# A change to a kernel

A Trainium2 kernel in raw Bass. Each change is traced through the code before it is run; then its result is given, and at the end why.

## The inputs

From the reference program:

~~~python
kernel_name = 'mk_perceiver_d1_seqx_r2_0635d6'
~~~

The reference program's inputs, by name, type and shape:

~~~text
x: float32 [32, 32, 1024]
ctx_512: float32 [32, 257, 256]
L0_xattn_Wq: float32 [1024, 1024]
L0_xattn_Wkv_expand: float32 [2048, 256]
L0_xattn_Wout: float32 [1024, 1024]
L0_attn_nu_log: float32 [128]
L0_attn_theta_log: float32 [128]
L0_attn_B_re: float32 [128, 1024]
L0_attn_B_im: float32 [128, 1024]
L0_attn_C_re: float32 [1024, 128]
L0_attn_C_im: float32 [1024, 128]
L0_attn_D: float32 [1024]
L0_ffn_in_gamma: float32 [1024]
L0_ffn_in_beta: float32 [1024]
L0_ffn_agg_w: float32 [1024, 1024]
L0_ffn_agg_b: float32 [1024]
L0_ffn_pn_gamma: float32 [1024]
L0_ffn_pn_beta: float32 [1024]
L0_ffn_d1_w: float32 [1024, 4096]
L0_ffn_d1_b: float32 [4096]
L0_ffn_d2_w: float32 [4096, 1024]
L0_ffn_d2_b: float32 [1024]
L0_ffn_bc_w: float32 [1024, 1024]
L0_ffn_bc_b: float32 [1024]
L0_ffn_gate_w: float32 [1024, 1024]
L0_ffn_gate_b: float32 [1024]
L0_ffn_out_gamma: float32 [1024]
L0_ffn_out_beta: float32 [1024]
~~~

## The kernel

This version passes the check below. Parts that the changes do not touch are left out, as marked.

~~~python
from contextlib import ExitStack
import concourse.bass as bass
from concourse import mybir
F32 = mybir.dt.float32
I32 = mybir.dt.int32
ALU = mybir.AluOpType
ACT = mybir.ActivationFunctionType
AX = mybir.AxisListType
P = 128
BANK = 512
TWO_PI = 6.283185307179586
MASKED = -1.0e38
LN_EPS = 1e-5
FFN_EPS = 1e-6
class Count:
    def __init__(self, sem):
        self.sem, self.n, self.term = sem, 0, 0
    def one(self, instruction, by=1):
        instruction.then_inc(self.sem, by)
        self.n += by
        return self.term + self.n
    def enter(self, turn, per_turn):
        self.start, self.per_turn, self.term = self.n, per_turn, turn * per_turn
    def leave(self, turns):
        assert self.n - self.start == self.per_turn, (self.n - self.start, self.per_turn)
        self.n, self.term = self.start + turns * self.per_turn, 0
def build(nc, x, ctx_512, Wq, Wkv, Wout, nu_log, theta_log, B_re, B_im, C_re, C_im, Dskip,
          in_gamma, in_beta, agg_w, agg_b, pn_gamma, pn_beta, d1_w, d1_b, d2_w, d2_b,
          bc_w, bc_b, gate_w, gate_b, out_gamma, out_beta, out):
    NB, SQ, D = x.shape
    L = ctx_512.shape[2]
    HEADS = 16
    HD = D // HEADS
    KD, KL = D // P, L // P
    BT = P // SQ
    G = NB // BT
    NST = nu_log.shape[0]
    HID = d1_w.shape[1]
    NJ = 4
    W4 = D // NJ
    H4 = HID // NJ
    STEPS = 4
# ... lines 43 to 46 left out
    with ExitStack() as ctx:
        mem = ctx.enter_context(nc.sbuf_tensor("mem", [P, 53200], F32))
        ps = ctx.enter_context(nc.psum_tensor("ps", [P, 8 * BANK], F32))
        top = [0]
        def take(cols, at=None):
            lo = top[0] if at is None else at
            if at is None:
                top[0] += cols
            assert lo + cols <= 53200, lo + cols
            return mem[:, lo:lo + cols]
        def shaped(ap, **dims):
            return ap.rearrange("p (" + " ".join(dims) + ") -> p " + " ".join(dims), **dims)
        R_WQ = 0
        R_WKV = KD * D
        R_O = R_WKV + KL * 2 * D
        R_WO = R_O + G * D
        R_BC = R_WO + KD * D
        R_T = R_BC + 4 * D
# ... lines 65 to 79 left out
        R_U = top[0]
# ... lines 81 to 97 left out
        R_STATE = top[0]
        state = [shaped(take(2 * BT * 48), c=2, b=BT, t=48) for _ in range(2)]
        stmp = shaped(take(2 * P), c=2, b=BT, t=SQ)
        R_H = top[0]
        hT = shaped(take(2 * P), c=2, b=BT, t=SQ)
        R_SKIP = top[0]
        dskip = take(D)
        zst = take(D, R_U)
        zT = shaped(take(D, R_U + D), k=KD, t=P)
        hid = take(H4, R_U)
        hidT = shaped(take(H4, R_T + D), c=H4 // P, m=P)
        th = take(W4, R_U + 4 * D)
        thb = take(W4, R_U + 4 * D + W4)
        tn = take(W4, R_U + 4 * D + 2 * W4)
# ... lines 112 to 132 left out
        SLOT = 2 * D
# ... lines 134 to 137 left out
        RING, RES = len(ring), len(resident)
        EARLY = 6
        assert R_STATE + 2 * 2 * BT * 48 + 2 * P == R_U + 8 * D
        D1P = 2 * KD
        D2P = HID // P // 2
        PIECES = D1P + D2P
# ... lines 144 to 166 left out
        x2_d = nc.dram_tensor("x2_spill", [G, P, D], F32, kind="Internal").ap()
        gate_d = nc.dram_tensor("gate_spill", [G, P, D], F32, kind="Internal").ap()
        def bank(i, cols=BANK):
            return ps[:, i * BANK:i * BANK + cols]
        TA, TB = bank(0), bank(1)
        def sem(name):
            return ctx.enter_context(nc.semaphore(name))
# ... lines 174 to 188 left out
        a_full, a_free = sem("a_full"), sem("a_free")
# ... lines 190 to 210 left out
        gw_loaded = sem("gw_loaded")
        slot_in = [sem(f"slot_in{i}") for i in range(RING)]
        slot_used = sem("slot_used")
        res_in = sem("res_in")
# ... lines 215 to 221 left out
        g_full, g_read = sem("g_full"), sem("g_read")
        sig_ready = sem("sig_ready")
        x2_stored = sem("x2_stored")
        res_late = sem("res_late")
        th_loaded, zx_loaded = sem("th_loaded"), sem("zx_loaded")
        gate_stored = sem("gate_stored")
# ... lines 228 to 238 left out
        z_added, centred = sem("z_added"), sem("centred")
        block = ctx.enter_context(nc.Block())
        NA0 = NB0 = KD + 4
        PER_TILE = 3
        NB1 = NB0 + PER_TILE * G
        N_RING = PIECES - RES
        RESIDENT_Q = [1, 3, 5, 7, 9, 11, 15, 18, 20, 22, 24, 26, 29, 31]
        BC_DONE = 2 * (KD // 2) + STEPS * N_RING
        NB2 = NB1 + 2 * G
        AGG = KD // 2
        chunk_of = [(j, c) for j in range(NJ) for c in range(2)]
        def piece_source(q):
            if q < D1P:
                i, k = divmod(q, KD)
                return d1_w[k * P:(k + 1) * P, :].rearrange("p (j n) -> p j n", j=NJ)[:, :, i * BANK:(i + 1) * BANK]
            c, jp = divmod(q - D1P, 2)
            return d2_w.rearrange("(j c p) n -> p c j n", j=NJ, c=H4 // P)[:, c, 2 * jp:2 * jp + 2, :]
        def as_piece(slot, q):
            return shaped(slot, j=NJ, n=BANK) if q < D1P else shaped(slot, j=2, n=D)
        @block.sync
        def _(sp):
            def load_ctx(g):
                for j in range(BT):
                    sp.dma_start(ctx_in[32 * j:32 * j + SQ, :], ctx_512[g * BT + j, 0:SQ, :])\
                      .then_inc(ctx_loaded, 16)
            def load_prep(g):
                sp.dma_start(raw_wo, wo_t[g, :, :]).then_inc(wo_loaded, 16)
                for n, w in enumerate((C_re, C_im)):
                    sp.dma_start(raw_bc[:, n * P:(n + 1) * P], w[bass.ts(g, P), :]).then_inc(bc_loaded, 16)
                for n, w in enumerate((B_re, B_im)):
                    sp.dma_start(raw_bc[:, (2 + n) * P:(3 + n) * P], w[:, bass.ts(g, P)])\
                      .then_inc(bc_loaded, 16)
            sp.dma_start(x_in, x_t[0, :, :]).then_inc(x_loaded, 16)
            for n in range(KD + 4):
                s = n % 4
                if n >= 4:
                    sp.wait_ge(a_free, n - 3)
                    sp.wait_ge(b_free, n - 3)
                if n >= 4:
# ... lines 278 to 286 left out
            sp.dma_start(x_in, x_t[1, :, :]).then_inc(x_loaded, 16)
            sp.dma_start(dskip, Dskip[None, :].broadcast_to([P, D])).then_inc(dskip_loaded, 16)
            def next_tile(it):
                sp.wait_ge(a_free, NA0 + PER_TILE * it + PER_TILE)
                sp.wait_ge(b_free, NB0 + PER_TILE * it + PER_TILE)
                load_ctx(it + 1)
                load_prep(it + 1)
                sp.wait_ge(xn_ready, it + 2)
# ... lines 295 to 299 left out
            for name, w in (("in_g", in_gamma), ("in_b", in_beta), ("agg_b", agg_b), ("pn_g", pn_gamma),
                            ("pn_b", pn_beta), ("d2_b", d2_b), ("bc_b", bc_b)):
                for j in range(NJ):
                    sp.dma_start(packed[name][32 * j:32 * j + 32, :],
                                 w[None, j * W4:(j + 1) * W4].broadcast_to([32, W4])).then_inc(par_loaded, 16)
            bc_v = bc_w.rearrange("(n j p) d -> n p j d", j=2, p=P)
            def store_x2(g, x2=x2):
                sp.wait_ge(c_read, 2 * g + 3)
                sp.dma_start(x2_d[g, :, :], x2).then_inc(x2_stored, 16)
            def next_x(g):
                sp.wait_ge(y_read, 2 * g)
                sp.dma_start(x_in, x_t[g, :, :]).then_inc(x_loaded, 16)
            def load_resident(r):
                sp.dma_start(as_piece(resident[r], RESIDENT_Q[r]), piece_source(RESIDENT_Q[r])).then_inc(res_late, 16)
            next_x(1)
            d2_v = d2_w.rearrange("(j c p) n -> p c j n", j=NJ, c=H4 // P)
# ... lines 316 to 325 left out
            sp.wait_ge(y_full, 2 * G)
            sp.dma_start(gw, gate_w.rearrange("(k p) n -> p k n", p=P)).then_inc(gw_loaded, 16)
            last = x2_d.rearrange("g (b s) d -> (g b) s d", s=SQ)
            old = NB - 2 * BT
            sp.wait_ge(xd_ready, G)
            sp.wait_ge(x2_stored, 16 * (G - 2))
            for j in range(NJ):
                sp.dma_start(th[32 * j:32 * j + old, :], last[0:old, SQ - 1, j * W4:(j + 1) * W4])\
                  .then_inc(th_loaded, 16)
            sp.wait_ge(bu_full, G)
            load_resident(EARLY + 5)
            sp.dma_start(gate_bias, gate_b[None, :].broadcast_to([P, D])).then_inc(gbias_loaded, 16)
            for j in range(NJ):
                sp.dma_start(d1_bias[32 * j:32 * j + 32, :],
                             d1_b[None, j * H4:(j + 1) * H4].broadcast_to([32, H4])).then_inc(gbias_loaded, 16)
            for g, tile in ((G - 2, x2), (G - 1, x2_last)):
                sp.wait_ge(c_read, 2 * g + 3)
# ... lines 343 to 388 left out
            def then(instruction):
                pool.wait_ge(pool_chain, chain.one(instruction))
            def ones_where_zero(ap, base, pattern):
                return nc.gpsimd.affine_select(out=ap, in_=ap, compare_op=ALU.not_equal, fill=1.0, base=base,
                                               pattern=pattern, channel_multiplier=1)
# ... lines 394 to 408 left out
            def power_of(dst, src, exponent):
                return nc.gpsimd.tensor_tensor(dst, src, exponent, ALU.pow)
# ... lines 411 to 424 left out
            def load_o(g):
                nc.gpsimd.tensor_copy(o_st, o_all[:, g, :]).then_inc(ost_ready, 1)
            def residual(g, xd=xd):
                pool.wait_ge(var_ready, G + g + 1)
                power_of(rstd, veps, power).then_inc(rstd_ready, 1)
                if xd is not xd_last:
                    pool.wait_ge(c_read, 2 * g + 1)
                pool.wait_ge(x1n_ready, g + 1)
                nc.gpsimd.tensor_tensor(xd, x1n, dskip, ALU.mult).then_inc(xd_half, 1)
                pool.wait_ge(xd_half, g + 1)
                nc.gpsimd.tensor_tensor(xd, xd, x1, ALU.add).then_inc(xd_ready, 1)
# ... lines 436 to 463 left out
            def skipped(t):
                pool.wait_ge(tz_ready, t + 1)
                nc.gpsimd.tensor_tensor(x_back[:, t, :], x_back[:, t, :], t_beta, ALU.add).then_inc(skip_ready, 1)
# ... lines 467 to 477 left out
        def _(act):
            A = Count(a_free)
            qk, vv = Count(qk_evac), Count(v_evac)
            def copy(dst, src):
                return nc.scalar.activation(dst, src, ACT.Copy)
            def bank_a(dst, src=None):
                act.wait_ge(a_full, A.term + A.n + 1)
                A.one(copy(dst, shaped(TA, k=4, n=P) if src is None else src))
            act.dma_start(ssm[:, 0:1], nu_log[:, None]).then_inc(ssm_in, 16)
            act.dma_start(ssm[:, 1:2], theta_log[:, None]).then_inc(ssm_in, 16)
            act.wait_ge(ssm_in, 32)
            nc.scalar.activation(ssm[:, 2:4], ssm[:, 0:2], ACT.Exp).then_inc(ssm_act, 1)
# ... lines 490 to 502 left out
            def transposed(g):
                bank_a(xnT[:, 0:4, :])
                bank_a(ctxT, shaped(TA[:, 0:L], k=KL, n=P))
            def projected(g):
                for dst in (qT, kT):
                    for f in range(2):
                        act.wait_ge(qk_full, qk.term + qk.n + 1)
                        qk.one(copy(dst[:, 4 * f:4 * f + 4, :], shaped(bank(2 + f), c=4, t=P)))
                    if dst is qT:
                        bank_a(woT[:, 4:8, bass.ts(g, P)])
                for n in range(2):
                    act.wait_ge(v_full, vv.term + vv.n + 1)
                    vv.one(copy(v[:, n * BANK:(n + 1) * BANK], bank(4 + n)))
            def exponentials(g):
                act.wait_ge(shifted_ready, g + 1)
                nc.scalar.activation(probs, scores.rearrange("p h k -> p (h k)"), ACT.Exp,
                                     scale=float(HD) ** -0.5).then_inc(exp_ready, 1)
# ... lines 520 to 534 left out
            for r in range(EARLY):
                act.dma_start(as_piece(resident[r], RESIDENT_Q[r]), piece_source(RESIDENT_Q[r])).then_inc(res_in, 16)
            agg_v = agg_w.rearrange("(n j p) d -> n p j d", j=2, p=P)
            for m in range(1):
# ... lines 539 to 544 left out
            def bu(g):
                act.wait_ge(bu_full, g + 1)
                for c in range(2):
                    last = nc.scalar.activation(state[0][:, c, :, 16:16 + SQ],
                                                shaped(bank(6)[:, c * P:(c + 1) * P], b=BT, t=SQ),
                                                ACT.Copy, scale=gam)
                last.then_inc(bu_evac, 1)
# ... lines 552 to 565 left out
            def z_tile(dst, src, t):
                at = slice(t, t + 1) if isinstance(t, int) else bass.ds(t, 1)
                return nc.scalar.activation(dst, src, ACT.Identity, scale=zscale[:, at], bias=zshift[:, at])
            def z_load(t, transposed_before):
                act.wait_ge(b_full, transposed_before)
                act.dma_start(zst, x2_d[t, :, :]).then_inc(zx_loaded, 16)
            def z_norm(t):
                act.wait_ge(zx_loaded, 16 * t + 16)
                z_tile(zst, zst, t).then_inc(z_ready, 1)
            def gate_store(t):
                act.wait_ge(g_read, 2 * t + 4)
                act.dma_start(gate_d[t, :, :], gate_out).then_inc(gate_stored, 16)
            def before_hidden(step):
                bank_a(zT[:, 0:4, :])
                z_load(2 * step + 1, NB2 + 3 * step + 1)
                bank_a(tT, shaped(TA[:, 0:2 * P], c=2, m=P))
                z_norm(2 * step + 1)
                bank_a(zT[:, 0:4, :])
                gate_store(2 * step)
            def hidden(step, more):
                for i in range(2):
                    act.wait_ge(hsum_ready, 2 * step + i + 1)
                    part = hid[:, i * BANK:(i + 1) * BANK]
                    nc.scalar.activation(part, part, ACT.Gelu).then_inc(hid_ready, 1)
                bank_a(hidT[:, 0:4, :])
                if more:
                    z_load(2 * step + 2, NB2 + 3 * step + 3)
                    z_norm(2 * step + 2)
                gate_store(2 * step + 1)
            act.wait_ge(x2_stored, 16 * (G - 2))
            act.wait_ge(y_read, 2 * G)
            z_load(0, NB2)
            act.wait_ge(zshift_ready, 1)
            z_norm(0)
            bank_a(tT, shaped(TA[:, 0:2 * P], c=2, m=P))
            act.wait_ge(x2_stored, 16 * G)
            before_hidden(0)
            with act.Fori(0, STEPS - 1) as step:
                A.enter(step, 4)
                hidden(step, True)
                before_hidden(step + 1)
                A.leave(STEPS - 1)
            hidden(STEPS - 1, False)
            bank_a(tT, shaped(TA[:, 0:2 * P], c=2, m=P))
            def sigmoid_and_z(t):
                act.wait_ge(back_in[t % 2], 32 * (t // 2 + 1))
                nc.scalar.activation(gate_back[:, t, :], gate_back[:, t, :], ACT.Sigmoid).then_inc(sig_ready, 1)
                z_tile(t_z[t], x_back[:, t, :], t).then_inc(tz_ready, 1)
            act.wait_ge(g_read, 2 * G + 2)
            for t in range(G):
                sigmoid_and_z(t)
        @block.vector
        def _(dve):
            chain = Count(dve_chain)
            B = Count(b_free)
            def then(instruction):
                dve.wait_ge(dve_chain, chain.one(instruction))
            def bank_b(dst, src=None):
                dve.wait_ge(b_full, B.term + B.n + 1)
                B.one(nc.vector.tensor_copy(dst, shaped(TB, k=4, n=P) if src is None else src))
            def settled():
                dve.sem_inc(passed_dve, 1)
            def moments(src, eps):
                for i in range(2):
                    ins = nc.vector.bn_stats(s6[:, i, :], src[:, i * BANK:(i + 1) * BANK])
                    chain.one(ins) if i == 0 else then(ins)
                settled()
                then(nc.vector.bn_aggr(mv, s6))
                nc.vector.tensor_scalar_add(veps, mv[:, 1:2], eps).then_inc(var_ready, 1)
            def norm(dst, src, n):
                dve.wait_ge(rstd_ready, n + 1)
                return nc.vector.tensor_scalar(dst, src, mv[:, 0:1], rstd, ALU.subtract, ALU.mult)
            def layer_norm(g):
                dve.wait_ge(x_loaded, 16 * g + 16)
                moments(x_in, LN_EPS)
                norm(xn, x_in, g).then_inc(xn_ready, 1)
# ... lines 642 to 658 left out
            def powers():
# ... lines 660 to 663 left out
                then(ts(col[12], col[12], -1.0, 1.0, ALU.mult, ALU.add))
                ts(col[12], col[12], 0.0, None, ALU.max).then_inc(ssm_pool, 1)
                then(tt(apow[:, 0, 0:1], col[7], col[11], ALU.mult))
                then(tt(apow[:, 0, 1:2], col[7], col[8], ALU.mult))
# ... lines 668 to 688 left out
            def prepared_o(g):
                bank_b(woT[:, 0:4, bass.ts(g, P)])
            def prepared_bc(g):
                dve.wait_ge(b_full, B.term + B.n + 1)
                nc.vector.tensor_copy(cT[:, 0, bass.ts(g, P)], TB[:, 0:P])
                nc.vector.tensor_scalar_mul(cT[:, 1, bass.ts(g, P)], TB[:, P:2 * P], -1.0)
                B.one(nc.vector.tensor_copy(bT[:, :, g, :], shaped(TB[:, 2 * P:4 * P], c=2, n=P)))
            def softmax(g):
                dve.wait_ge(s_full, g + 1)
                mask = causal[:, None, :].broadcast_to([P, HEADS // 2, SQ])
                for e in range(2):
                    ins = tt(scores[:, e::2, :], shaped(bank(6 + e)[:, 0:BANK // 2], h=HEADS // 2, k=SQ), mask, ALU.add)
                    chain.one(ins) if e == 0 else ins.then_inc(s_read, 1)
                dve.wait_ge(s_read, g + 2)
                then(nc.vector.reduce_max(mx, scores, axis=AX.X))
# ... lines 704 to 712 left out
            def attention_out(g):
                for n in range(2):
                    dve.wait_ge(o_full, 2 * g + n + 1)
                    tt(o_all[:, g, n * BANK:(n + 1) * BANK], bank(4 + n), ri[:, 8 * n:8 * n + 8, None].broadcast_to([P, 8, HD]), ALU.mult)\
                        .then_inc(o_evac, 1)
# ... lines 718 to 725 left out
            def attend(it, more):
                bank_b(xnT[:, 4:8, :])
                softmax(it)
                prepared_o(it + 1)
                if more:
                    layer_norm(it + 2)
                attention_out(it)
                prepared_bc(it + 1)
# ... lines 734 to 739 left out
            softmax(G - 1)
            def residual(g, n, meanwhile=None):
                h = slice(n * BANK, (n + 1) * BANK)
                if n == 0:
# ... lines 744 to 754 left out
                then(nc.vector.bn_aggr(mv, s6))
                nc.vector.tensor_scalar_add(veps, mv[:, 1:2], LN_EPS).then_inc(var_ready, 1)
                if meanwhile:
                    meanwhile()
                norm(x1n, x1, G + g).then_inc(x1n_ready, 1)
            def recurrence(g, before=()):
                dve.wait_ge(bu_evac, g + 2)
                for l in range(5):
# ... lines 763 to 772 left out
                    ins = stt(to[:, 1], src[:, 0, :, old], b, stmp[:, 1], ALU.mult, ALU.add)
                    then(ins) if l < 4 else ins.then_inc(h_ready, 1)
            def add_states(g, first, more, xd=xd, at=4, x2=x2):
                dve.wait_ge(xd_ready, g + 1)
                if not first and x2 is not x2_last:
                    dve.wait_ge(x2_stored, 16 * g)
                for n in range(2):
                    h = slice(n * BANK, (n + 1) * BANK)
# ... lines 781 to 795 left out
            residual(0, 1, lambda: bank_b(oT[:, 4:8, :]))
            def turn(g, first, more):
                bank_b(x1nT[:, 4:8, :])
                dve.wait_ge(xd_ready, g)
                residual(g, 0)
                recurrence(g - 1)
                residual(g, 1)
                add_states(g - 1, first, more)
# ... lines 804 to 812 left out
            recurrence(G - 2, {1: lambda: bank_b(x1nT[:, 4:8, :])})
            recurrence(G - 1, {4: lambda: dve.wait_ge(c_full, 2 * G - 2)})
            add_states(G - 2, False, False)
            add_states(G - 1, False, False, xd_last, 2, x2_last)
            dve.wait_ge(dve_chain, chain.n)
            ts(vz, mvz[:, :, 1], LN_EPS, None, ALU.add).then_inc(zv_ready, 1)
            dve.wait_ge(zr_ready, 1)
            then(tt(zshift, mvz[:, :, 0], zscale, ALU.mult))
            ts(zshift, zshift, -1.0, None, ALU.mult).then_inc(zshift_ready, 1)
            st_n, p_n = Count(st_in), Count(p_read)
            def packed_norm(dst, src, eps, n, meanwhile=None):
                then(nc.vector.bn_stats(s6f, src))
                st_n.one(tt(s24, s6f[:, None, :].broadcast_to([P, NJ, 6]),
                            group_mask[:, :, None].broadcast_to([P, NJ, 6]), ALU.mult))
                if meanwhile:
                    meanwhile()
                dve.wait_ge(st_full, st_n.term + st_n.n)
                settled()
                then(nc.vector.bn_aggr(mv, bank(7)[:, 0:24]))
                nc.vector.tensor_scalar_add(veps, mv[:, 1:2], eps).then_inc(var_ready, 1)
                then(norm(dst, src, n))
            dve.wait_ge(par_loaded, 16 * 7 * NJ)
            dve.wait_ge(th_loaded, 48 * NJ)
            dve.wait_ge(const_ready, 2)
            packed_norm(tn, th, LN_EPS, 2 * G)
            packed_norm(thb, tn, FFN_EPS, 2 * G + 1)
            then(tt(thb, thb, packed["in_g"], ALU.mult))
            tt(tn, thb, packed["in_b"], ALU.add).then_inc(tn_ready, 1)
            dve.wait_ge(slot_used, AGG)
            then(tt(th, bank(6)[:, 0:W4], packed["agg_b"], ALU.add))
            dve.wait_ge(gbias_loaded, 16 * (1 + NJ))
            dve.wait_ge(x2_stored, 16 * G)
            dve.sem_inc(g_read, 2)
            dve.sem_inc(gate_stored, 16)
            def gate_sum(t, n):
                h = slice(n * BANK, (n + 1) * BANK)
                dve.wait_ge(g_full, 2 * t + n + 1)
                if n == 0:
                    dve.wait_ge(gate_stored, 16 * t + 16)
                tt(gate_out[:, h], bank(4 + n), gate_bias[:, h], ALU.add).then_inc(g_read, 1)
            def hidden_sum(step, i):
                h = slice(i * BANK, (i + 1) * BANK)
                dve.wait_ge(hp_full, 2 * step + i + 1)
                tt(hid[:, h], bank(2 + i), d1_bias[:, h], ALU.add).then_inc(hsum_ready, 1)
            with dve.Fori(0, STEPS) as step:
                B.enter(step, 3), chain.enter(step, 6), st_n.enter(step, 1)
                packed_norm(tn, th, FFN_EPS, step + 2 * G + 2, lambda: bank_b(zT[:, 4:8, :]))
                then(tt(tn, tn, packed["pn_g"], ALU.mult))
                tt(tn, tn, packed["pn_b"], ALU.add).then_inc(tn_ready, 1)
                then(tt(thb, th, packed["d2_b"], ALU.add))
                for i in range(2):
                    gate_sum(2 * step, i)
                bank_b(zT[:, 4:8, :])
                for i in range(2):
                    hidden_sum(step, i)
                bank_b(hidT[:, 4:8, :])
                for i in range(2):
                    gate_sum(2 * step + 1, i)
                dve.wait_ge(p_full, step + 1)
                then(tt(th, bank(6)[:, 0:W4], thb, ALU.add))
                B.leave(STEPS), chain.leave(STEPS), st_n.leave(STEPS)
            nc.vector.tensor_copy(tn, th).then_inc(tn_ready, 1)
            dve.wait_ge(slot_used, BC_DONE)
            dve.wait_ge(bzero, 1)
            for j in range(NJ):
                r = slice(32 * j, 32 * j + 32)
                last = tt(bcast[r, j, :], bank(6)[r, 0:W4], packed["bc_b"][r, :], ALU.add)
            last.then_inc(bc_ready, 1)
            def gated(t):
                dve.wait_ge(sig_ready, t + 1)
                for n in range(2):
                    h = slice(n * BANK, (n + 1) * BANK)
                    dve.wait_ge(bb_full, 2 * t + n + 1)
                    tt(gate_back[:, t, h], bank(2 + 2 * (t % 2) + n), gate_back[:, t, h], ALU.mult).then_inc(bb_read, 1)
            def finish(t):
                dve.wait_ge(rstd_ready, t + (2 * G + STEPS + 3))
                dve.wait_ge(skip_ready, t + 1)
                dve.wait_ge(centred, t + 1)
                stt(x_back[:, t, :], gate_back[:, t, :], t_rstd[t % 2], x_back[:, t, :], ALU.mult, ALU.add)\
                    .then_inc(fin_ready, 1)
            dve.wait_ge(tail_in, 32)
            gated(0)
            for t in range(G):
# ... lines 896 to 902 left out
                if t == 0:
                    dve.wait_ge(dve_chain, chain.n)
                else:
                    dve.wait_ge(z_added, t)
# ... lines 907 to 910 left out
                if t >= 2:
                    dve.wait_ge(fin_ready, t - 1)
                nc.vector.tensor_scalar_add(t_rstd[e], t_mv[e][:, 1:2], FFN_EPS).then_inc(var_ready, 1)
                stt(total, total, t_mv[e][:, 0:1], t_gamma, ALU.subtract, ALU.mult).then_inc(centred, 1)
                if t >= 1:
# ... lines 916 to 918 left out
        def _(pe):
            A, B = Count(a_full), Count(b_full)
            def four(fulls, free, dst, blocks):
                if not (isinstance(fulls.term, int) and fulls.term + fulls.n == 0):
                    pe.wait_ge(free, fulls.term + fulls.n)
                for i, b in enumerate(blocks):
                    last = nc.tensor.transpose(dst[:, i * P:(i + 1) * P], b, ident)
                fulls.one(last)
            def bank_a(*blocks):
                four(A, a_free, TA, blocks)
            def bank_b(*blocks):
                four(B, b_free, TB, blocks)
            def cols(ap, *ks):
                return [ap[:, k * P:(k + 1) * P] for k in ks]
            def product(dst, lhsTs, rhss):
                for k, (l, r) in enumerate(zip(lhsTs, rhss)):
                    last = nc.tensor.matmul(dst, l, r, start=(k == 0), stop=(k == len(lhsTs) - 1))
                return last
# ... lines 937 to 948 left out
            def transposes(g):
                pe.wait_ge(xn_ready, g + 1)
                bank_a(*cols(xn, 0, 1, 2, 3))
                bank_b(*cols(xn, 4, 5, 6, 7))
                pe.wait_ge(ctx_loaded, 16 * BT * g + 16 * BT)
                bank_a(*cols(ctx_in, 0, 1))
            def prepare_bc(g):
                pe.wait_ge(bc_loaded, 64 * g + 64)
                bank_b(*cols(raw_bc, 0, 1, 2, 3))
            def heads_product(f, w, acts, ks):
                for c in range(4 * f, 4 * f + 4):
                    last = product(bank(2 + f)[:, (c % 4) * P:(c % 4 + 1) * P],
                                   [w[:, k, c * P:(c + 1) * P] for k in range(ks)],
                                   [acts[:, k, :] for k in range(ks)])
                last.then_inc(qk_full, 1)
            def queries(g, first):
                pe.wait_ge(a_free, A.term + A.n)
                pe.wait_ge(b_free, B.term + B.n)
                for f in range(2):
                    if not first:
                        pe.wait_ge(qk_evac, 4 * g - 1 + f)
                    heads_product(f, wqT, xnT, KD)
                    if f == 0:
                        pe.wait_ge(wo_loaded, 16 * g + 16)
                        bank_b(*cols(raw_wo, 0, 1, 2, 3))
                bank_a(*cols(raw_wo, 4, 5, 6, 7))
            def keys(g):
                for f in range(2):
                    pe.wait_ge(qk_evac, 4 * g + f + 1)
                    heads_product(f, wkvT, ctxT, KL)
            def values(g, first):
                for n in range(2):
                    if not first:
                        pe.wait_ge(o_evac, 2 * g - 1 + n)
                    product(bank(4 + n), [ctxT[:, k, :] for k in range(KL)],
                            [wkvT[:, k, D + n * BANK:D + (n + 1) * BANK] for k in range(KL)]).then_inc(v_full, 1)
            def score(g):
                pe.wait_ge(qk_evac, 4 * g + 4)
                pe.wait_ge(s_read, g + 1)
                pe.sem_inc(passed_pe, 1)
                for c in range(KD):
                    for e in range(2):
                        for j in range(BT):
                            r, t = slice(64 * e, 64 * e + HD), slice(32 * j, 32 * j + SQ)
                            last = nc.tensor.matmul(bank(6 + e)[t, c * SQ:(c + 1) * SQ], qT[r, c, t], kT[r, c, t],
                                                    start=True, stop=True)
                last.then_inc(s_full, 1)
            def weighted(g):
                pe.wait_ge(pT_ready, g + 1)
                pe.wait_ge(v_evac, 2 * g + 2)
                for n in range(2):
                    for h in range(8 * n, 8 * n + 8):
                        last = nc.tensor.matmul(bank(4 + n)[:, (h % 8) * HD:(h % 8 + 1) * HD], probsT[:, h, :],
                                                v[:, h * HD:(h + 1) * HD], start=True, stop=True)
                    last.then_inc(o_full, 1)
# ... lines 1004 to 1018 left out
            def load_o(g):
                pe.wait_ge(ost_ready, g + 1)
                bank_a(*cols(o_st, 0, 1, 2, 3))
                bank_b(*cols(o_st, 4, 5, 6, 7))
            def project(g, n, first=False):
                if not first:
                    pe.wait_ge(y_read, 2 * g - 1 + n)
                product(bank(2 + n), [oT[:, k, :] for k in range(KD)],
                        [woT[:, k, n * BANK:(n + 1) * BANK] for k in range(KD)]).then_inc(y_full, 1)
            def transpose_x1n(g):
                pe.wait_ge(x1n_ready, g + 1)
                bank_a(*cols(x1n, 0, 1, 2, 3))
                bank_b(*cols(x1n, 4, 5, 6, 7))
            def inputs(g):
                pe.wait_ge(bu_evac, g + 1)
                pe.wait_ge(a_free, A.term + A.n)
                pe.wait_ge(b_free, B.term + B.n)
                for c in range(2):
                    last = product(bank(6)[:, c * P:(c + 1) * P], [bT[:, c, k, :] for k in range(KD)],
                                   [x1nT[:, k, :] for k in range(KD)])
                last.then_inc(bu_full, 1)
            def outputs(g, first, at=4):
                pe.wait_ge(h_ready, g + 1)
                for n in range(2):
                    if not first:
                        pe.wait_ge(c_read, 2 * g + n)
                    product(bank(at + n), [hT[:, c].rearrange("p b t -> p (b t)") for c in range(2)],
                            [cT[:, c, n * BANK:(n + 1) * BANK] for c in range(2)]).then_inc(c_full, 1)
            score(G - 1)
            load_o(0)
            pe.wait_ge(a_free, A.n)
            pe.wait_ge(b_free, B.n)
            project(0, 0, True)
            weighted(G - 1)
            project(0, 1, True)
            load_o(1)
            pe.wait_ge(a_free, A.n)
            pe.wait_ge(b_free, B.n)
            project(1, 0)
# ... lines 1058 to 1062 left out
            def turn(g):
                transpose_x1n(g - 1)
                project(g, 0)
                inputs(g - 1)
                project(g, 1)
                outputs(g - 1, False)
                load_o(g + 1)
# ... lines 1070 to 1084 left out
            used = Count(slot_used)
            def stats(n):
                pe.wait_ge(st_in, n)
                nc.tensor.matmul(bank(7)[:, 0:24], same_row, small[:, 107:131], start=True, stop=True)\
                    .then_inc(st_full, 1)
            def transposed_thought(n):
                pe.wait_ge(tn_ready, n)
                bank_a(*cols(tn, 0, 1))
            def streamed(s):
                fills[s].n += 16
                pe.wait_ge(slot_in[s], fills[s].term + fills[s].n)
            def rows_product(n0):
                for n in range(AGG):
                    s = (n0 + n) % RING
                    streamed(s)
                    piece = shaped(ring[s], j=2, n=D)
                    for c in range(2):
                        k = 2 * n + c
                        for j in range(NJ):
                            last = nc.tensor.matmul(bank(6)[32 * j:32 * j + 32, 0:W4],
                                                    tT[:, k % 2, 32 * (k // 2):32 * (k // 2) + 32],
                                                    piece[:, c, j * W4:(j + 1) * W4],
                                                    start=(k == 0), stop=(k == KD - 1))
                    used.one(last)
            stats(1)
            stats(2)
            transposed_thought(1)
            pe.wait_ge(a_free, A.n)
            rows_product(0)
            pe.wait_ge(res_in, 16 * EARLY)
            pe.wait_ge(gw_loaded, 16)
            def z_transposes(t):
                pe.wait_ge(z_ready, t + 1)
                bank_a(*cols(zst, 0, 1, 2, 3))
                bank_b(*cols(zst, 4, 5, 6, 7))
            def gate_product(t, u):
                n, k = divmod(u, KD)
                if k == 0:
                    pe.wait_ge(g_read, 2 * t + n + 1)
                last = nc.tensor.matmul(bank(4 + n), zT[:, k, :], gw[:, k, n * BANK:(n + 1) * BANK],
                                        start=(k == 0), stop=(k == KD - 1))
                if k == KD - 1:
                    last.then_inc(g_full, 1)
            def gates(t, lo, hi):
                for u in range(lo, hi):
                    gate_product(t, u)
            def next_piece(q, m):
                if q in RESIDENT_Q:
                    return as_piece(resident[RESIDENT_Q.index(q)], q), m
                streamed((AGG + m) % RING)
                return as_piece(ring[(AGG + m) % RING], q), m + 1
            with pe.Fori(0, STEPS) as step:
                A.enter(step, 4), B.enter(step, 3), used.enter(step, N_RING)
                for f in fills:
                    f.enter(step, 16 * N_RING // RING)
                m = 0
                z_transposes(2 * step)
                stats(step + 3)
                pe.wait_ge(a_free, A.term + A.n)
                pe.wait_ge(b_free, B.term + B.n)
                gates(2 * step, 0, 4)
                transposed_thought(step + 2)
                gates(2 * step, 4, 6)
                pe.wait_ge(a_free, A.term + A.n)
                for q in range(D1P):
                    i, k = divmod(q, KD)
                    if q == RESIDENT_Q[EARLY]:
                        pe.wait_ge(res_late, 16 * (RES - EARLY))
                    piece, m = next_piece(q, m)
                    for j in range(NJ):
                        last = nc.tensor.matmul(bank(2 + i)[32 * j:32 * j + 32, :],
                                                tT[:, k % 2, 32 * (k // 2):32 * (k // 2) + 32],
                                                piece[:, j, :], start=(k == 0), stop=(k == KD - 1))
                    if k == KD - 1:
                        last.then_inc(hp_full, 1)
                    else:
                        used.one(last) if q not in RESIDENT_Q else None
                    if q < 10:
                        gate_product(2 * step, 6 + q)
                    if q == 9:
                        z_transposes(2 * step + 1)
                    if q == 11:
                        pe.wait_ge(a_free, A.term + A.n)
                        pe.wait_ge(b_free, B.term + B.n)
                    if q in (11, 14):
                        gate_product(2 * step + 1, (q - 11) // 3)
                gates(2 * step + 1, 2, 4)
                pe.wait_ge(hid_ready, 2 * step + 1)
                bank_a(*cols(hid, 0, 1, 2, 3))
                gates(2 * step + 1, 4, 5)
                pe.wait_ge(hid_ready, 2 * step + 2)
                bank_b(*cols(hid, 4, 5, 6, 7))
                gates(2 * step + 1, 5, 8)
                pe.wait_ge(a_free, A.term + A.n)
                for q in range(D1P, PIECES):
                    c, jp = divmod(q - D1P, 2)
                    if c == H4 // P // 2 and jp == 0:
                        pe.wait_ge(b_free, B.term + B.n)
                    piece, m = next_piece(q, m)
# ... lines 1184 to 1188 left out
                                                    piece[:, jj, n * W4:(n + 1) * W4],
                                                    start=(c == 0 and j == 0), stop=(q == PIECES - 1 and jj == 1))
                    if q == PIECES - 1:
                        last.then_inc(p_full, 1)
                    elif q not in RESIDENT_Q:
                        used.one(last)
                    if q % 2:
                        gate_product(2 * step + 1, 8 + (q - D1P) // 2)
                A.leave(STEPS), B.leave(STEPS), used.leave(STEPS)
                for f in fills:
                    f.leave(STEPS)
            transposed_thought(STEPS + 2)
            pe.wait_ge(a_free, A.n)
            rows_product(AGG + STEPS * N_RING)
            pe.wait_ge(bc_ready, 1)
            pe.wait_ge(g_read, 2 * G + 2)
            for t in range(G):
                for n in range(2):
                    if t >= 2:
                        pe.wait_ge(bb_read, 2 * t - 3 + n)
                    nc.tensor.matmul(bank(2 + 2 * (t % 2) + n), spread[:, t, :],
                                     bcast.rearrange("p j n -> p (j n)")[:, n * BANK:(n + 1) * BANK],
                                     start=True, stop=True).then_inc(bb_full, 1)
_INS = ["x", "ctx_512", "L0_xattn_Wq", "L0_xattn_Wkv_expand", "L0_xattn_Wout", "L0_attn_nu_log",
        "L0_attn_theta_log", "L0_attn_B_re", "L0_attn_B_im", "L0_attn_C_re", "L0_attn_C_im", "L0_attn_D",
# ... lines 1214 to 1216 left out
def kernel(**inputs):
# ... lines 1218 to 1223 left out
    for name in _INS:
        a = _np.ascontiguousarray(inputs[name])
        arrays[f"in_{name}_dram"] = a
        args.append(nc.dram_tensor(f"in_{name}_dram", a.shape, _mybir.dt.from_np(a.dtype), kind="ExternalInput").ap())
    shape = inputs["x"].shape
    args.append(nc.dram_tensor("out_0_dram", shape, _mybir.dt.float32, kind="ExternalOutput").ap())
# ... lines 1230 to 1233 left out
~~~

## The check

Each version is built for the chip and then run in the instruction-level simulator with its race detector on. The run must end, and the outputs must be finite and agree with the reference within bounds. A version can fail by a data race, a semaphore race, a deadlock, NaN or inf, wrong values, a read of memory that it has not written, or a refusal by the build. The simulator fills memory that was never written with NaN and refuses most reads of bytes that still belong to an earlier tile. The race detector takes semaphore waits and drains, with what follows from them, as order. Queue order serves between TensorE's matmuls and transposes, except in the row-tile case below; on another engine it does not order a compute instruction's write after an earlier compute instruction's read, whatever the distance. It also counts as data races, when nothing orders them, two engines on one PSUM bank and 32-partition quadrant, reads included; two matmuls from different row tiles of one tiling mode into one bank and quadrant; and two Pool instructions in which different Q7 cores both read or both write the same 16 partitions, the cores being counted from each operand's start partition. A wait on an engine's compute instruction covers its earlier compute instructions. Most reads of SBUF or PSUM bytes last written under another tensor's name are refused, padding included.

## Change 1, to the kernel above

~~~diff
--- before.py
+++ after.py
@@ -242,7 +242,7 @@
         PER_TILE = 3
         NB1 = NB0 + PER_TILE * G
         N_RING = PIECES - RES
-        RESIDENT_Q = [1, 3, 5, 7, 9, 11, 15, 18, 20, 22, 24, 26, 29, 31]
+        RESIDENT_Q = [1, 3, 5, 7, 9, 11, 13, 18, 20, 22, 24, 15, 27, 31]
         BC_DONE = 2 * (KD // 2) + STEPS * N_RING
         NB2 = NB1 + 2 * G
         AGG = KD // 2
@@ -575,13 +575,16 @@
             def gate_store(t):
                 act.wait_ge(g_read, 2 * t + 4)
                 act.dma_start(gate_d[t, :, :], gate_out).then_inc(gate_stored, 16)
-            def before_hidden(step):
+            def before_hidden(step, more):
                 bank_a(zT[:, 0:4, :])
-                z_load(2 * step + 1, NB2 + 3 * step + 1)
+                if more:
+                    z_load(2 * step + 2, NB2 + 3 * step + 2)
+                gate_store(2 * step)
                 bank_a(tT, shaped(TA[:, 0:2 * P], c=2, m=P))
-                z_norm(2 * step + 1)
-                bank_a(zT[:, 0:4, :])
-                gate_store(2 * step)
+                if more:
+                    z_norm(2 * step + 2)
+                    bank_a(zT[:, 0:4, :])
+                    gate_store(2 * step + 1)
             def hidden(step, more):
                 for i in range(2):
                     act.wait_ge(hsum_ready, 2 * step + i + 1)
@@ -589,23 +592,29 @@
                     nc.scalar.activation(part, part, ACT.Gelu).then_inc(hid_ready, 1)
                 bank_a(hidT[:, 0:4, :])
                 if more:
-                    z_load(2 * step + 2, NB2 + 3 * step + 3)
-                    z_norm(2 * step + 2)
-                gate_store(2 * step + 1)
+                    z_load(2 * step + 3, NB2 + 3 * step + 4)
+                    z_norm(2 * step + 3)
             act.wait_ge(x2_stored, 16 * (G - 2))
             act.wait_ge(y_read, 2 * G)
             z_load(0, NB2)
             act.wait_ge(zshift_ready, 1)
             z_norm(0)
+            act.wait_ge(x2_stored, 16 * G)
+            act.wait_ge(th_loaded, 48 * NJ)
+            bank_a(zT[:, 0:4, :])
+            z_load(1, NB2 + 1)
             bank_a(tT, shaped(TA[:, 0:2 * P], c=2, m=P))
-            act.wait_ge(x2_stored, 16 * G)
-            before_hidden(0)
-            with act.Fori(0, STEPS - 1) as step:
+            z_norm(1)
+            before_hidden(0, True)
+            with act.Fori(0, STEPS - 2) as step:
                 A.enter(step, 4)
                 hidden(step, True)
-                before_hidden(step + 1)
-                A.leave(STEPS - 1)
+                before_hidden(step + 1, True)
+                A.leave(STEPS - 2)
+            hidden(STEPS - 2, True)
+            before_hidden(STEPS - 1, False)
             hidden(STEPS - 1, False)
+            gate_store(G - 1)
             bank_a(tT, shaped(TA[:, 0:2 * P], c=2, m=P))
             def sigmoid_and_z(t):
                 act.wait_ge(back_in[t % 2], 32 * (t // 2 + 1))
@@ -834,14 +843,14 @@
             dve.wait_ge(par_loaded, 16 * 7 * NJ)
             dve.wait_ge(th_loaded, 48 * NJ)
             dve.wait_ge(const_ready, 2)
-            packed_norm(tn, th, LN_EPS, 2 * G)
+            dve.wait_ge(x2_stored, 16 * G)
+            packed_norm(tn, th, LN_EPS, 2 * G, lambda: bank_b(zT[:, 4:8, :]))
             packed_norm(thb, tn, FFN_EPS, 2 * G + 1)
             then(tt(thb, thb, packed["in_g"], ALU.mult))
             tt(tn, thb, packed["in_b"], ALU.add).then_inc(tn_ready, 1)
             dve.wait_ge(slot_used, AGG)
             then(tt(th, bank(6)[:, 0:W4], packed["agg_b"], ALU.add))
             dve.wait_ge(gbias_loaded, 16 * (1 + NJ))
-            dve.wait_ge(x2_stored, 16 * G)
             dve.sem_inc(g_read, 2)
             dve.sem_inc(gate_stored, 16)
             def gate_sum(t, n):
@@ -854,23 +863,31 @@
                 h = slice(i * BANK, (i + 1) * BANK)
                 dve.wait_ge(hp_full, 2 * step + i + 1)
                 tt(hid[:, h], bank(2 + i), d1_bias[:, h], ALU.add).then_inc(hsum_ready, 1)
-            with dve.Fori(0, STEPS) as step:
-                B.enter(step, 3), chain.enter(step, 6), st_n.enter(step, 1)
-                packed_norm(tn, th, FFN_EPS, step + 2 * G + 2, lambda: bank_b(zT[:, 4:8, :]))
+            def thinking(step, more):
+                first, second = 2 * step + 1, 2 * step + 2
+                def meanwhile():
+                    bank_b(zT[:, 4:8, :])
+                    gate_sum(2 * step, 1)
+                packed_norm(tn, th, FFN_EPS, step + 2 * G + 2, meanwhile)
                 then(tt(tn, tn, packed["pn_g"], ALU.mult))
                 tt(tn, tn, packed["pn_b"], ALU.add).then_inc(tn_ready, 1)
                 then(tt(thb, th, packed["d2_b"], ALU.add))
-                for i in range(2):
-                    gate_sum(2 * step, i)
-                bank_b(zT[:, 4:8, :])
+                gate_sum(first, 0)
+                if more:
+                    gate_sum(first, 1)
+                    bank_b(zT[:, 4:8, :])
                 for i in range(2):
                     hidden_sum(step, i)
                 bank_b(hidT[:, 4:8, :])
-                for i in range(2):
-                    gate_sum(2 * step + 1, i)
+                gate_sum(second, 0) if more else gate_sum(first, 1)
                 dve.wait_ge(p_full, step + 1)
                 then(tt(th, bank(6)[:, 0:W4], thb, ALU.add))
-                B.leave(STEPS), chain.leave(STEPS), st_n.leave(STEPS)
+            gate_sum(0, 0)
+            with dve.Fori(0, STEPS - 1) as step:
+                B.enter(step, 3), chain.enter(step, 6), st_n.enter(step, 1)
+                thinking(step, True)
+                B.leave(STEPS - 1), chain.leave(STEPS - 1), st_n.leave(STEPS - 1)
+            thinking(STEPS - 1, False)
             nc.vector.tensor_copy(tn, th).then_inc(tn_ready, 1)
             dve.wait_ge(slot_used, BC_DONE)
             dve.wait_ge(bzero, 1)
@@ -1093,7 +1110,7 @@
             def streamed(s):
                 fills[s].n += 16
                 pe.wait_ge(slot_in[s], fills[s].term + fills[s].n)
-            def rows_product(n0):
+            def rows_product(n0, between=None):
                 for n in range(AGG):
                     s = (n0 + n) % RING
                     streamed(s)
@@ -1106,13 +1123,8 @@
                                                     piece[:, c, j * W4:(j + 1) * W4],
                                                     start=(k == 0), stop=(k == KD - 1))
                     used.one(last)
-            stats(1)
-            stats(2)
-            transposed_thought(1)
-            pe.wait_ge(a_free, A.n)
-            rows_product(0)
-            pe.wait_ge(res_in, 16 * EARLY)
-            pe.wait_ge(gw_loaded, 16)
+                    if between:
+                        between(n)
             def z_transposes(t):
                 pe.wait_ge(z_ready, t + 1)
                 bank_a(*cols(zst, 0, 1, 2, 3))
@@ -1133,18 +1145,18 @@
                     return as_piece(resident[RESIDENT_Q.index(q)], q), m
                 streamed((AGG + m) % RING)
                 return as_piece(ring[(AGG + m) % RING], q), m + 1
-            with pe.Fori(0, STEPS) as step:
-                A.enter(step, 4), B.enter(step, 3), used.enter(step, N_RING)
-                for f in fills:
-                    f.enter(step, 16 * N_RING // RING)
-                m = 0
-                z_transposes(2 * step)
-                stats(step + 3)
+            def transposed_z(t):
+                z_transposes(t)
                 pe.wait_ge(a_free, A.term + A.n)
                 pe.wait_ge(b_free, B.term + B.n)
-                gates(2 * step, 0, 4)
+            def thinking(step, more):
+                first, second = 2 * step + 1, 2 * step + 2
+                m = 0
+                stats(step + 3)
+                transposed_z(first)
+                gates(first, 0, 2)
                 transposed_thought(step + 2)
-                gates(2 * step, 4, 6)
+                gates(first, 2, 4)
                 pe.wait_ge(a_free, A.term + A.n)
                 for q in range(D1P):
                     i, k = divmod(q, KD)
@@ -1159,22 +1171,20 @@
                         last.then_inc(hp_full, 1)
                     else:
                         used.one(last) if q not in RESIDENT_Q else None
-                    if q < 10:
-                        gate_product(2 * step, 6 + q)
-                    if q == 9:
-                        z_transposes(2 * step + 1)
-                    if q == 11:
+                    if more and q < 12 or q < 6:
+                        gate_product(first, 4 + q)
+                    if more and q == 11:
+                        z_transposes(second)
+                    if more and q == 14:
                         pe.wait_ge(a_free, A.term + A.n)
                         pe.wait_ge(b_free, B.term + B.n)
-                    if q in (11, 14):
-                        gate_product(2 * step + 1, (q - 11) // 3)
-                gates(2 * step + 1, 2, 4)
+                        gate_product(second, 0)
+                gates(second, 1, 3) if more else gates(first, 10, 12)
                 pe.wait_ge(hid_ready, 2 * step + 1)
                 bank_a(*cols(hid, 0, 1, 2, 3))
-                gates(2 * step + 1, 4, 5)
                 pe.wait_ge(hid_ready, 2 * step + 2)
                 bank_b(*cols(hid, 4, 5, 6, 7))
-                gates(2 * step + 1, 5, 8)
+                gates(second, 3, 5) if more else gates(first, 12, 14)
                 pe.wait_ge(a_free, A.term + A.n)
                 for q in range(D1P, PIECES):
                     c, jp = divmod(q - D1P, 2)
@@ -1192,11 +1202,33 @@
                         last.then_inc(p_full, 1)
                     elif q not in RESIDENT_Q:
                         used.one(last)
-                    if q % 2:
-                        gate_product(2 * step + 1, 8 + (q - D1P) // 2)
-                A.leave(STEPS), B.leave(STEPS), used.leave(STEPS)
+                    if more and q % 2:
+                        gate_product(second, 5 + (q - D1P) // 2)
+                    if not more and q in (D1P + 1, D1P + 3):
+                        gate_product(first, 14 + (q - D1P) // 2)
+                if more:
+                    gates(second, 13, 16)
+            pe.wait_ge(gw_loaded, 16)
+            transposed_z(0)
+            gates(0, 0, 1)
+            stats(1)
+            gates(0, 1, 3)
+            stats(2)
+            gates(0, 3, 6)
+            transposed_thought(1)
+            pe.wait_ge(a_free, A.n)
+            rows_product(0, lambda n: gates(0, 6 + 2 * n, 8 + 2 * n))
+            gates(0, 14, 16)
+            pe.wait_ge(res_in, 16 * EARLY)
+            with pe.Fori(0, STEPS - 1) as step:
+                A.enter(step, 4), B.enter(step, 3), used.enter(step, N_RING)
                 for f in fills:
-                    f.leave(STEPS)
+                    f.enter(step, 16 * N_RING // RING)
+                thinking(step, True)
+                A.leave(STEPS - 1), B.leave(STEPS - 1), used.leave(STEPS - 1)
+                for f in fills:
+                    f.leave(STEPS - 1)
+            thinking(STEPS - 1, False)
             transposed_thought(STEPS + 2)
             pe.wait_ge(a_free, A.n)
             rows_product(AGG + STEPS * N_RING)
~~~

### Trace

1. Hunks in order.
- `RESIDENT_Q`: 15 moves from index 6 to 11, 13 enters at index 6, and 26, 29 become 27. It touches `resident`, the ring order and `res_late`.
- ACT `before_hidden(step, more)`, `hidden`, prologue: z tiles run one ahead. It touches `zst`, `zT`, `tT`, TA, `b_full`, `x2_stored`, `th_loaded`, `g_read`, `gate_stored`; the Fori goes from 3 trips to 2.
- DVE prologue: the `x2_stored` wait moves above the first `packed_norm`, which gains a `bank_b(zT[:, 4:8, :])`.
- DVE loop becomes `thinking(step, more)`, 3 trips plus a tail, with `gate_sum(0, 0)` in front.
- PE `rows_product` gains `between`; the old prologue is removed.
- PE loop becomes `thinking`, 3 trips plus a tail. The new prologue puts `gates(0, ...)` among `stats` and `rows_product(0)`.

2. Sizes. Eight transposed blocks in `zT` give KD = 8 and D = 1024. `hid` spans two banks, so H4 = 1024 and HID = 4096. D1P = 16, D2P = 16, PIECES = 32, W4 = 256, AGG = 4. Two gate tiles per step and STEPS = 4 give G = 8.

3. Residents. The list has 14 entries, so N_RING = 18 as before. Question: does each ring piece still give one `slot_used`? The pieces whose increment goes to `hp_full` or `p_full` are q = 7, 15 and 31. All three are in the new list, so `used` gets 18 per trip.
Does the late wait come in time? `RESIDENT_Q[EARLY]` is 13 and the late D1 entries are 13 and 15. The wait `pe.wait_ge(res_late, 16 * (RES - EARLY))` stands at q = 13, before both. The sync queue's ring loads are partly left out, so their order is not judged.

4. Builder counts. PE per trip with `more`: A has z(first), thought, z(second), hid = 4; B has z(first), z(second), hid = 3. These match `A.enter(step, 4), B.enter(step, 3)`.
DVE: chain has `bn_stats`, `bn_aggr`, norm, pn_g, thb, th = 6; B has `meanwhile`, z(second), hidT = 3; `st_n` has 1.
ACT: hidT, zT, tT, zT = 4. No assertion in `leave` fires.

5. ACT prologue. `z_load(0, NB2)` and `z_norm(0)` give `z_ready` = 1. ACT then waits for `x2_stored` 128 and `th_loaded`, and for TA in `bank_a(zT[:, 0:4, :])`. `z_load(1, NB2 + 1)` waits for the first B transposition out of `zst`. PE issues the A transposes before the B transposes, and a wait on an engine's compute instruction covers its earlier compute instructions. The overwrite of `zst` is ordered.

6. PE prologue, traced alone. `pe.wait_ge(gw_loaded, 16)` is met by the sync queue after `y_full`. `transposed_z(0)` waits for `z_ready` >= 1, fills TA and TB, then waits for `a_free` and `b_free`.
ACT frees TA as in step 5. DVE frees TB only inside the first `packed_norm`, in `meanwhile`, which stands before its `st_full` wait. So far there is no cycle: PE passes `transposed_z(0)`.

7. Next on PE is `gates(0, 0, 1)`, which calls `gate_product(0, 0)`. There n = 0 and k = 0, so it runs `pe.wait_ge(g_read, 2 * t + n + 1)`, which is `g_read` >= 1. Question: who has raised `g_read` by then?
The printed sources are `dve.sem_inc(g_read, 2)` and the `g_read` increment in `gate_sum`. The first `gate_sum(0, 0)` comes after the `sem_inc`, and it needs `g_full`, which this gate would raise. So the initial 2 must come first.

8. DVE order up to that line:
- `packed_norm(tn, th, LN_EPS, 2 * G, ...)`: `bn_stats`, the increment of `st_in` to 1, `bank_b`, then `dve.wait_ge(st_full, st_n.term + st_n.n)`, which is `st_full` >= 1.
- The second `packed_norm`: `st_full` >= 2.
- `tn_ready`, then `dve.wait_ge(slot_used, AGG)`, which is 4.
- `gbias_loaded`, and only then `dve.sem_inc(g_read, 2)`.

The change moved the `x2_stored` wait up but left this increment in place.

9. Who raises `st_full`? `stats` on PE, with `.then_inc(st_full, 1)`. The new order is `gates(0, 0, 1)`, then `stats(1)`. PE stands at `g_read` >= 1 and cannot issue `stats(1)`. DVE stands at `st_full` >= 1 and cannot reach the increment.
The overview page of the Trainium skill states that each engine has its own instruction stream and synchronizes only through semaphores. Neither stream can skip its wait.

10. Could an omitted line raise `g_read` earlier? The accounting says no. ACT's `gate_store(0)` waits for 4 = 2 + 2, and the end waits for `2 * G + 2` = 18 = 2 + 16 sums. One more increment would let `gate_store` pass before its sum. The old PE order ran `stats(1)`, `stats(2)` and `rows_product(0)` before any gate, so the late increment was enough there. Here even `slot_used` = 4 comes only from the `rows_product(0)` behind the blocked gate.

11. Other engines. ACT has freed TA, reads zT and loads tile 1, then blocks in `bank_a(tT, ...)`, since `transposed_thought(1)` is behind the gate on PE. Pool is partly left out, but `rstd` for norm 2G needs `var_ready` from the blocked DVE. Nothing outside the pair breaks the cycle.

12. Could a race come first? zT's bytes, `R_U + D` to `R_U + 2 * D`, are written by ACT and DVE after `x2_stored` 128; the last users of that region are partly left out. The `zst` rewrite closed in step 5. PE's TA and TB transposes wait for `a_free` and `b_free` in `four`. Nothing printed gives an earlier fault. The loops' later places, such as the `g_read` counts in `thinking`, are never reached.

13. Weighing. The cycle in steps 7 to 9 holds on every schedule: PE waits for `g_read` before `stats(1)`, and DVE raises `g_read` only after `st_full` and `slot_used`. The counts pass at build time, and no operand is illegal. The forecast is a hang in the thinking prologue.

Verdict before the run: it deadlocks (chance of passing: 3 in 100).

### Result

The version deadlocked.

~~~text
DeadlockException: Deadlock detected!
simulate(): machine quiescent with 42 timeline(s) still parked — deadlock:
  core 0 I-1791: parked on SemWait { wait: SyncWait { sync_type: semaphore, id: 158, ant_name: Some("st_full"), wait_mode: sem_ge_imm, wait_value: Some(1), wait_reg: None }, receive_overhead_ns: 11 }
  core 0 I-2987: parked on SemWait { wait: SyncWait { sync_type: semaphore, id: 168, ant_name: Some("g_read"), wait_mode: sem_ge_imm, wait_value: Some(1), wait_reg: None }, receive_overhead_ns: 29 }
  core 0 I-308: parked on SemWait { wait: SyncWait { sync_type: semaphore, id: 153, ant_name: Some("slot_used"), wait_mode: sem_ge_imm, wait_value: Some(1), wait_reg: None }, receive_overhead_ns: 0 }
  core 0 I-586: parked on SemWait { wait: SyncWait { sync_type: semaphore, id: 122, ant_name: Some("var_ready"), wait_mode: sem_ge_imm, wait_value: Some(17), wait_reg: None }, receive_overhead_ns: 35 }
[cut]
~~~

## Trying a fix

Steps 7 to 9 found this fault: the message's `g_read` wait value 1 is PE's first gate, and its `st_full` wait value 1 is DVE's first `packed_norm`. The initial credit of 2 must precede that norm, once the old bank reads have completed.

~~~diff
--- before.py
+++ after.py
@@ -845,4 +845,5 @@
             dve.wait_ge(const_ready, 2)
             dve.wait_ge(x2_stored, 16 * G)
+            dve.sem_inc(g_read, 2)
             packed_norm(tn, th, LN_EPS, 2 * G, lambda: bank_b(zT[:, 4:8, :]))
             packed_norm(thb, tn, FFN_EPS, 2 * G + 1)
@@ -852,5 +853,4 @@
             then(tt(th, bank(6)[:, 0:W4], packed["agg_b"], ALU.add))
             dve.wait_ge(gbias_loaded, 16 * (1 + NJ))
-            dve.sem_inc(g_read, 2)
             dve.sem_inc(gate_stored, 16)
             def gate_sum(t, n):
~~~

PE can then run all of `gates(0, ...)`, `stats` and `rows_product(0)` on the credit of 2. The chain wait on `zshift` covers DVE's last reads of banks 4 and 5. Totals stay at 18, and the printed counts close through the tail. The main risk is a fault hidden so far: `res_late` is now awaited at q = 13, and the ring and resident loads are partly left out. A pass is more likely than not. Chance of passing: 76 in 100.

The patched version passed the check.

The run confirms that the credit, raised before the first `packed_norm`, cures the cycle; the patched version was not run on a chip. The try's "must precede that norm" is stricter than the rule: an increment at the end of that norm's `meanwhile`, before its `st_full` wait, would break the same cycle. The `res_late` and ring risk in the forecast rested on left-out lines and did not show. The patch gives up none of the change and delays no gate: `transposed_z(0)` already waits for the `b_free` of the `bank_b` inside that norm. The printed code shows no other place to mend.

## Why change 1 failed

The rule comes from the code's waits and the skill: engines run separate streams and meet only at semaphores, so a credit must not stand behind work that its waiter issues only after the wait for that credit. The previous order protected the late credit, because `stats(1)`, `stats(2)` and `rows_product(0)` preceded every gate. A chip would hang too; not run.

The trace in hindsight. The cause is right; steps 7 to 9 decided it. Step 11 is false in "reads zT": `bank_a(zT[:, 0:4, :])` copies TA into zT, so ACT writes it; nothing in the verdict hangs on that. Step 7 is loose in "which this gate would raise": `g_full` comes from the last product of the half, `gate_product(0, 7)`, which lies behind the blocked `gate_product(0, 0)`. Step 4's "No assertion in `leave` fires" covers the `fills` counts as well, which depend on RING in left-out lines; the run settles that the build completed. Step 12 left the loops' later places unjudged, and the pass of the patched version shows no second fault there.

To carry over. When work is hoisted ahead of other work on one engine, find the first increment that lets its opening wait pass, initial credits included, and check that the engine giving the credit needs, before that increment, nothing the hoisted wait now delays.
